# A change to a kernel

A Trainium2 kernel in raw Bass. Each change is traced through the code before it is run; then its result is given, and at the end why.

## The inputs

From the reference program:

~~~python
kernel_name = 'mk_adaln_d1_jaxref_r4_8f7cc7'
_drawn_inputs = setup_inputs
def setup_inputs(seed: int=0):
    np.random.seed(seed)
    _w = jnp.asarray
    def _L0_attn_setup():
        import jax, jax.numpy as jnp
        import numpy as np
        import math
        DIM = 256
        H = 16
        DK = DIM // H
        SEG = 128
        NN = 2
        DIL = 4
        B, L = (2, 2048)
        def _attn(q, k, v):
            scores = jnp.einsum('bshqd,bshkd->bshqk', q, k) / math.sqrt(q.shape[-1])
            a = jax.nn.softmax(scores, axis=-1)
            return jnp.einsum('bshqk,bshkd->bshqd', a, v)
        key = jax.random.key(seed)
        ks = jax.random.split(key, 9)
        scale = 1.0 / math.sqrt(DIM)
        def lin(k):
            return jax.random.normal(k, (DIM, DIM), jnp.float32) * scale
        return {'x': jax.random.normal(ks[0], (B, L, DIM), jnp.float32), 'Wq': lin(ks[1]), 'bq': jnp.zeros((DIM,), jnp.float32), 'Wk': lin(ks[2]), 'bk': jnp.zeros((DIM,), jnp.float32), 'Wv': lin(ks[3]), 'bv': jnp.zeros((DIM,), jnp.float32), 'Wo': lin(ks[4]), 'bo': jnp.zeros((DIM,), jnp.float32)}
    _L0_attn_in = _L0_attn_setup()
    def _L0_ffn_setup():
        import jax, jax.numpy as jnp
        import numpy as np
        B, N, D, E, R, K = (4, 512, 256, 8, 64, 2)
        key = jax.random.key(seed)
        ks = jax.random.split(key, 5)
        scale = 0.02
        return {'x': jax.random.normal(ks[0], (B, N, D), dtype=jnp.float32), 'gate_w': jax.random.normal(ks[1], (D, E), dtype=jnp.float32) * scale, 'Wu': jax.random.normal(ks[2], (E, D, R), dtype=jnp.float32) * scale, 'Wv': jax.random.normal(ks[3], (E, D, R), dtype=jnp.float32) * scale, 'Wo': jax.random.normal(ks[4], (E, R, D), dtype=jnp.float32) * scale}
    _L0_ffn_in = _L0_ffn_setup()
    _L0_c = _w((lambda *s: np.random.randn(*s).astype(np.float32) * 0.05)(8, 256))
    _L0_wmod = _w((lambda *s: np.random.randn(*s).astype(np.float32) * 0.05)(256, 6 * 256) * 256 ** (-0.5))
    _d = {'L0_attn_x': _L0_attn_in['x'], 'L0_attn_Wq': _L0_attn_in['Wq'], 'L0_attn_bq': _L0_attn_in['bq'], 'L0_attn_Wk': _L0_attn_in['Wk'], 'L0_attn_bk': _L0_attn_in['bk'], 'L0_attn_Wv': _L0_attn_in['Wv'], 'L0_attn_bv': _L0_attn_in['bv'], 'L0_attn_Wo': _L0_attn_in['Wo'], 'L0_attn_bo': _L0_attn_in['bo'], 'L0_ffn_gate_w': _L0_ffn_in['gate_w'], 'L0_ffn_Wu': _L0_ffn_in['Wu'], 'L0_ffn_Wv': _L0_ffn_in['Wv'], 'L0_ffn_Wo': _L0_ffn_in['Wo'], 'L0_c': _L0_c, 'L0_wmod': _L0_wmod}
    _x0 = _d['L0_attn_x']
    _d['L0_attn_x'] = jax.random.normal(jax.random.fold_in(jax.random.key(seed), 1), (8, 2048, 256), dtype=_x0.dtype)
    del _x0
    return _d
def setup_inputs(seed=0):
    import zlib
    import numpy as np
    out = dict(_drawn_inputs(seed))
    spreads = {'L0_attn_bq': (0.0, 0.8),
     'L0_attn_bk': (0.0, 0.8),
     'L0_attn_bv': (0.0, 0.1),
     'L0_attn_bo': (0.0, 0.332)}
    factors = {'L0_ffn_gate_w': 8.0, 'L0_ffn_Wu': 8.0, 'L0_ffn_Wv': 8.0, 'L0_ffn_Wo': 8.0}
    for name, (base, spread) in spreads.items():
        noise = np.random.default_rng([zlib.crc32(name.encode()), seed]).standard_normal(out[name].shape)
        drawn = base * np.exp(spread * noise) if base else spread * noise
        out[name] = jnp.asarray(drawn.astype(out[name].dtype))
    for name, factor in factors.items():
        out[name] = (out[name] * factor).astype(out[name].dtype)
    return out
~~~

## The kernel

This version passes the check below. Parts that the changes do not touch are left out, as marked.

~~~python
from contextlib import ExitStack
import concourse.bass as bass
from concourse import mybir
ALU = mybir.AluOpType
ACT = mybir.ActivationFunctionType
AX_X = mybir.AxisListType.X
F32 = mybir.dt.float32
F32R = mybir.dt.float32r
BF16 = mybir.dt.bfloat16
U32 = mybir.dt.uint32
P = 128
DIM = 256
CH = DIM // P
HEADS = 16
DK = DIM // HEADS
HP = HEADS // CH
DIL = 4
ND = P // DIL
NG = 5
NEXP, RANK = 8, 64
ER = NEXP * RANK
EPS = 1e-5
SLOTS = 12
STACK = 6 * DK
ROWS = STACK + 2 * SLOTS
Q_PARTS = [0, 0, 1, 0, 2, 1]
K_PARTS = [0, 1, 0, 2, 0, 1]
VW = DK + 1
RING = 4
PROBS = 4
CONST_LOADS = 32
SILU_READY = 1
GATES_READY = 15
SETUP_V = 42
ONEHOT_READY = 7
SETUP_P = 10
def view(ap, dims):
    return bass.AP(ap.tensor, ap.offset, [ap.ap[0]] + [list(d) for d in dims])
def wait(eng, sem, value):
    if not (isinstance(value, int) and value <= 0):
        eng.wait_ge(sem, value)
def wait_apart(eng, sem, value, passed):
    if not (isinstance(value, int) and value <= 0):
        eng.wait_ge(sem, value)
        eng.sem_inc(passed, 1)
def adaln_block(nc, x, wq, bq, wk, bk, wv, bv, wo, bo, gate_w, w_up, w_gate, w_down, c, wmod, out):
# ... lines 47 to 55 left out
    with ctx:
        def sb(name, shape, dt=F32):
            return ctx.enter_context(nc.sbuf_tensor(name, shape, dt))
        def sem(name):
            return ctx.enter_context(nc.semaphore(name))
        part_scr = nc.dram_tensor("part_scr", [RING, 2, P, 3, CH * 2 * P], BF16, kind="Internal").ap()
        vseg_words = ND * HEADS * VW
        v_scr = nc.dram_tensor("v_scr", [batches * (segs + 4), ND, HEADS * VW], F32, kind="Internal").ap()
        m_scr = nc.dram_tensor("m_scr", [RING, 2, NG, HEADS, 2, P], BF16, kind="Internal").ap()
        g_scr = nc.dram_tensor("g_scr", [batches, 3 * DIM], F32, kind="Internal").ap()
# ... lines 66 to 79 left out
        QS = sb("QS", [P, RING, HP, CH, 2 * P], BF16)
        KS = sb("KS", [P, RING, HP, CH, 2 * P], BF16)
        KD = sb("KD", [P, HP * CH, SLOTS, ND], BF16)
# ... lines 83 to 111 left out
        oT_hi = sb("oT_hi", [P, CH, 2 * P], F32R)
# ... lines 113 to 127 left out
        th = sb("th", [P, ER])
        s_act = sb("s_act", [P, 2, ER])
        y32 = sb("y32", [P, 2, DIM])
        sT_hi = sb("sT_hi", [P, 2, 4, P], F32R)
        sT_lo = sb("sT_lo", [P, 2, 4, P], F32R)
        gtmp = view(x_res[0:batches, 0, 0, 0:1], [(2 * DIM, 2), (1, 2 * DIM)])
        stage = view(KS[:, 0, 0, 0, 0:2 * P].bitcast(F32), [(1, 8192)])
        ps_m = [ctx.enter_context(nc.psum_tensor(f"ps_m{n}", [P, 512], F32)) for n in range(2)]
        ps_s = [ctx.enter_context(nc.psum_tensor(f"ps_s{n}", [P, 512], F32)) for n in range(2)]
        ps_o = [ctx.enter_context(nc.psum_tensor(f"ps_o{n}", [P, 512], F32)) for n in range(2)]
        ps_d = [ctx.enter_context(nc.psum_tensor(f"ps_d{n}", [P, 512], F32)) for n in range(2)]
        lgts = ps_d[0][:, 0:2 * NEXP]
        maxT = [ps_d[i][0:NG * HEADS, 0:P] for i in range(2)]
        const_in = sem("const_in")
        gates_out = sem("gates_out")
        pads_out = sem("pads_out")
        w_ready = sem("w_ready")
        setup_v = sem("setup_v")
        setup_p = sem("setup_p")
        setup_a = sem("setup_a")
        setup_t = sem("setup_t")
        x_loaded = sem("x_loaded")
        res_loaded = sem("res_loaded")
        part_out = [sem("qpart_out"), sem("kpart_out")]
        stack_in = [sem("q_stacked"), sem("k_stacked")]
# ... lines 153 to 160 left out
        oT_done = sem("oT_done")
        attn_done = sem("attn_done")
# ... lines 163 to 175 left out
        qk_evac = sem("qk_evac")
        qk_split = sem("qk_split")
        v_evac = sem("v_evac")
# ... lines 179 to 181 left out
        mT_evac = sem("mT_evac")
# ... lines 183 to 186 left out
        oT_evac = sem("oT_evac")
        oT_split = sem("oT_split")
# ... lines 189 to 201 left out
        s2_done = sem("s2_done")
        s3_done = sem("s3_done")
        sT_evac = sem("sT_evac")
        sT_split = sem("sT_split")
# ... lines 206 to 217 left out
        def on(pair):
            return not isinstance(pair, int) or 0 <= pair < pairs
        def done(pair):
            return min(max(pair + 1, 0), pairs) if isinstance(pair, int) else pair + 1
        def rows_of(t, pair):
            if isinstance(pair, int):
                return t[pair]
            return t[bass.ds(pair, 1)].rearrange("a p i d -> (a p) i d")
        def run_steps(eng, step):
            for p in range(-4, RING):
                step(p, p % RING)
            with eng.Fori(1, pairs // RING - 1) as it:
                for u in range(RING):
                    step(RING * it + u, u)
            for p in range(pairs - RING, pairs + 2):
                step(p, p % RING)
        def seq_of(pair):
            return pair >> seq_shift
        def v_slot(pair):
            return (pair + 2 * seq_of(pair)) * 2 + 2
        @block.sync
        def _(sp):
            loads = 0
            def const_load(dst, src):
                sp.dma_start(dst, src).then_inc(const_in, 16)
                return 1
            def staged(at, n):
                return stage[:, at:at + n]
# ... lines 246 to 282 left out
            def maxima(pair, u, i):
                wait_apart(sp, mT_evac, 2 * pair + i + 1, settled)
                sp.dma_start(m_scr[u, i].rearrange("g h a q -> (g h) a q"), mT[0:NG * HEADS, :, :]).then_inc(m_out, 16)
                wait_apart(sp, m_out, 16 * (2 * pair + i + 1), settled)
                wait_apart(sp, m_in[i], 32 * pair, settled)
                for a in range(2):
                    row = STACK + a * SLOTS + 2 * u + i
                    sp.dma_start(QS[row:row + NG, u, :, :, i * P:(i + 1) * P].rearrange("g j k q -> g (j k) q"),
                                 m_scr[u, i, :, :, a, :]).then_inc(m_in[i], 16)
            def stacks(pair, u, n):
                wait_apart(sp, part_out[n], 16 * (pair + 1), settled)
                wait_apart(sp, ss_done, 16 * (pair - RING + 1), settled)
                wait_apart(sp, stack_in[n], 96 * pair, settled)
                dst = (QS, KS)[n]
                for blk, part in enumerate((Q_PARTS, K_PARTS)[n]):
                    row = 3 * CH * 2 * P
                    src = bass.AP(part_scr.tensor, part_scr[u, n, 0, part, 0:1].offset,
                                  [[row, DK], [DK * row, HP], [1, CH * 2 * P]])
                    sp.dma_start(dst[blk * DK:(blk + 1) * DK, u, :, :, :].rearrange("c j k t -> c j (k t)"),
                                 src).then_inc(stack_in[n], 16)
            def step(p, u):
# ... lines 304 to 314 left out
                if on(p):
                    wait_apart(sp, v_out, 16 * done(p + 1), settled)
                    wait_apart(sp, vblk_done, 2 * p, settled)
                    sp.dma_start(v_dil[:, 1, :], neighbours(v_slot(p) + 1)).then_inc(vdil_in[1], 16)
                if on(p + 1):
                    wait_apart(sp, v_out, 16 * done(p + 2), settled)
                    wait_apart(sp, vblk_done, 2 * p + 1, settled)
                    sp.dma_start(v_dil[:, 0, :], neighbours(v_slot(p + 1))).then_inc(vdil_in[0], 16)
# ... lines 323 to 336 left out
                if on(p + 3):
                    wait_apart(sp, v_out, 16 * (p + 3), settled)
                    wait_apart(sp, v_evac, p + 4, settled)
                    at = v_slot(p + 3)
                    sp.dma_start(
                        bass.AP(v_scr.tensor, at * vseg_words, [[HEADS * VW, ND], [vseg_words, 2], [1, HEADS * VW]]),
                        v_own[0:P:DIL, a, :, :, :].rearrange("p i h w -> p i (h w)")).then_inc(v_out, 16)
            def neighbours(slot):
                return bass.AP(v_scr.tensor, (slot - 2) * vseg_words,
                               [[3 * vseg_words, 2], [HEADS * VW, 2 * ND], [1, HEADS * VW]])
# ... lines 347 to 353 left out
        def _(pe):
            def split_mm(dst, stat, mov, first, last):
                (s_hi, s_lo), (m_hi, m_lo) = stat, mov
                nc.tensor.matmul(dst, s_hi, m_hi, start=first, stop=False)
                nc.tensor.matmul(dst, s_hi, m_lo, start=False, stop=False)
                return nc.tensor.matmul(dst, s_lo, m_hi, start=False, stop=last)
            def w(at, n):
                return w_hi[:, at:at + n], w_lo[:, at:at + n]
# ... lines 362 to 371 left out
            for n, m in enumerate((2, 5)):
                for kk in range(CH):
                    mm = nc.tensor.matmul(ps_d[1][0:batches, n * DIM:(n + 1) * DIM], sT_c[:, kk, :],
                                          mods[:, kk, m * DIM:(m + 1) * DIM], start=(kk == 0), stop=(kk == CH - 1))
            mm.then_inc(setup_t, 1)
            pe.wait_ge(setup_v, SETUP_V)
            pe.wait_ge(setup_p, SETUP_P)
            def bank_left(p, last, *before):
                wait(pe, *last)
                if isinstance(p, int):
                    for use in before:
                        wait(pe, *use)
            def x_transposed(p, u):
                pe.wait_ge(ln1_done, p + 1)
                bank_left(p, (s2_done, 2 * done(p - 5)), (qk_evac, 2 * done(p - 1)))
                for k in range(CH):
                    for i in range(2):
                        mm = nc.tensor.transpose(ps_d[0][:, (2 * k + i) * P:(2 * k + i + 1) * P],
                                                 x_in[:, u % 2, i, k * P:(k + 1) * P], ident[:, :])
                mm.then_inc(xT_done, 1)
            def down(p, i):
                pe.wait_ge(sT_split, 2 * p + 2)
                if i == 0:
                    bank_left(p, (oT_split, done(p + 1)))
                for e in range(4):
                    mm = split_mm(ps_d[1][:, i * DIM:(i + 1) * DIM], (sT_hi[:, i, e, :], sT_lo[:, i, e, :]),
                                  w(4096 + e * DIM, DIM), e == 0, e == 3)
                if i == 1:
                    mm.then_inc(down_done, 1)
            def maxima_transposed(p, i):
                pe.wait_ge(mp_done, 2 * p + i + 1)
                dst = maxT[i]
                if i == 1:
                    bank_left(p, (sT_split, 2 * done(p - 2)), (v_evac, done(p + 2)), (oT_split, done(p - 2)))
                else:
                    bank_left(p, (attn_evac, done(p - 2)), (qk_evac, 2 * done(p + 2)))
                for a in range(2):
                    mm = nc.tensor.transpose(dst[:, a * 64:(a + 1) * 64].bitcast(BF16),
                                             mparts[:, a, :, :].rearrange("p g h -> p (g h)"), identb[:, :])
                mm.then_inc(mT_done, 1)
            def experts_transposed(p, i):
                pe.wait_ge(s3_done, 2 * p + i + 1)
                if i == 0:
                    pe.wait_ge(s1_done, 2 * p + 2)
                else:
                    pe.wait_ge(sT_split, 2 * p + 1)
                for e in range(4):
                    mm = nc.tensor.transpose(ps_d[1][:, e * P:(e + 1) * P], s_act[:, i, e * P:(e + 1) * P],
                                             ident[:, :])
                mm.then_inc(sT_done, 1)
            def project(p, n):
                pe.wait_ge(h_split, p + 1)
                if n == 1:
                    pe.wait_ge(qk_evac, 2 * p + 1)
                for k in range(CH):
                    for kk in range(CH):
                        mm = split_mm(ps_d[0][:, k * 2 * P:(k + 1) * 2 * P],
                                      w(512 * n + kk * DIM + k * P, P),
                                      (h_hi[:, kk, :], h_lo[:, kk, :]), kk == 0, kk == CH - 1)
                mm.then_inc(qkv_done, 1)
            def project_v(p):
                bank_left(p, (mT_evac, 2 * done(p - 3)), (sT_split, 2 * done(p - 5)), (v_evac, p))
                for i in range(2):
                    for kk in range(CH):
                        mm = split_mm(ps_d[1][:, i * DIM:(i + 1) * DIM],
                                      (h_hi[:, kk, i * P:(i + 1) * P], h_lo[:, kk, i * P:(i + 1) * P]),
                                      w(1024 + kk * DIM, DIM), kk == 0, kk == CH - 1)
                mm.then_inc(qkv_done, 1)
            def o_transposed(p):
                pe.wait_ge(osum_done, 2 * p + 2)
                bank_left(p, (v_evac, done(p + 4)), (mT_evac, 2 * done(p + 1)), (sT_split, 2 * done(p - 1)))
                for k in range(CH):
                    for i in range(2):
                        mm = nc.tensor.transpose(
                            ps_d[1][:, (2 * k + i) * P:(2 * k + i + 1) * P],
                            o_sum[:, i, k * HP:(k + 1) * HP, :].rearrange("p h c -> p (h c)"), ident[:, :])
                mm.then_inc(oT_done, 1)
            def project_out(p):
                pe.wait_ge(oT_split, p + 1)
                bank_left(p, (qk_evac, 2 * done(p + 4)), (mT_evac, 2 * done(p + 1)), (s2_done, 2 * done(p - 1)))
                for i in range(2):
                    for kk in range(CH):
                        mm = split_mm(ps_d[0][:, i * DIM:(i + 1) * DIM],
                                      (oT_hi[:, kk, i * P:(i + 1) * P], oT_lo[:, kk, i * P:(i + 1) * P]),
                                      w(1536 + kk * DIM, DIM), kk == 0, kk == CH - 1)
                mm.then_inc(attn_done, 1)
            def g_transposed(p):
                pe.wait_ge(ln2_done, p + 1)
                pe.wait_ge(mT_evac, min(2 * p + 5, 2 * pairs) if isinstance(p, int) else 2 * p + 5)
                for k in range(CH):
                    for i in range(2):
                        mm = nc.tensor.transpose(ps_d[0][:, (2 * k + i) * P:(2 * k + i + 1) * P],
                                                 xn2[:, i, k * P:(k + 1) * P], ident[:, :])
                mm.then_inc(gT_done, 1)
            def gate_logits(p):
                pe.wait_ge(g_evac, p + 1)
                for i in range(2):
                    for kk in range(CH):
                        mm = nc.tensor.matmul(lgts[:, i * NEXP:(i + 1) * NEXP], g32[:, kk, i * P:(i + 1) * P],
                                              gatew[:, kk, :], start=(kk == 0), stop=(kk == CH - 1))
                mm.then_inc(lg_done, 1)
            def experts_up(p, i, n):
                pe.wait_ge(g_split, p + 1)
                if i == 1:
                    pe.wait_ge((s1_done, s2_done)[n], 2 * p + 1)
                elif n == 0:
                    bank_left(p, (y_done, done(p - 1)), (oT_split, p + 1))
                else:
                    pe.wait_ge(lg_read, p + 1)
                for kk in range(CH):
                    mm = split_mm(ps_d[1 - n][:, :],
                                  (g_hi[:, kk, i * P:(i + 1) * P], g_lo[:, kk, i * P:(i + 1) * P]),
                                  w(2048 + 1024 * n + 512 * kk, ER), kk == 0, kk == CH - 1)
                mm.then_inc(uv_done, 1)
            def near_keys(rows, j, k, r):
                return view(KD[0:rows, 2 * j + k, r, 0:1], [(3 * ND, 2), (1, 2 * ND)])
            def scores_for_max(p, u, t):
                i, j = divmod(t, HP)
                if t == 0:
                    pe.wait_ge(stack_in[0], 96 * (p + 1))
                    pe.wait_ge(stack_in[1], 96 * (p + 1))
                    pe.wait_ge(kd_done, min(2 * p + 3, 2 * pairs) if isinstance(p, int) else 2 * p + 3)
                if t == HP:
                    pe.wait_ge(kd_done, 2 * done(p + 1))
                wait(pe, max_done, 16 * p + t - 1)
                bank = ps_m[t % 2]
                own = slice(i * P, (i + 1) * P)
                for k in range(CH):
# ... lines 500 to 502 left out
                    mm = nc.tensor.matmul(bank[:, (2 * k + 1) * P:(2 * k + 2) * P], q,
                                          near_keys(STACK, j, k, 2 * u + i), start=True, stop=True)
                mm.then_inc(sm_done, 1)
            def scores_for_exp(p, u, t):
                i, j = divmod(t, HP)
                if j == 0:
                    pe.wait_ge(m_in[i], 32 * (p + 1))
                wait(pe, exp_done, 16 * p + t - 1)
                bank = ps_s[t % 2]
                own = slice(i * P, (i + 1) * P)
                for k in range(CH):
# ... lines 514 to 516 left out
                    for half in range(2):
                        slot = 2 * u + i + 3 * half
                        mm = nc.tensor.matmul(
                            bank[half * 2 * ND:(half + 1) * 2 * ND, (2 * k + 1) * P:(2 * k + 2) * P],
                            KD[0:ROWS, 2 * j + k, slot:slot + 2, :].rearrange("p s n -> p (s n)"), q,
                            start=True, stop=True)
                mm.then_inc(ss_done, 1)
            def probs_times_v(p, u, t):
                i, j = divmod(t, HP)
                pe.wait_ge(exp_done, 16 * p + t + 1)
                if t == 0:
                    pe.wait_ge(v_evac, p + 1)
                if j == 0:
                    pe.wait_ge(vblk_done, 2 * p + i + 1)
                if t % 2 == 0:
                    wait(pe, norm_done, 8 * p + t // 2 - 1)
                bank = ps_o[t // 2 % 2]
                for k in range(CH):
                    at = (2 * (t % 2) + k) * NG * VW
                    pr = probs[:, t % PROBS, k, :, :]
                    nc.tensor.matmul(bank[:, at:at + 4 * VW], pr[:, 1, :],
                                     v_blk[:, i, k * HP + j, :, :].rearrange("p g w -> p (g w)"),
                                     start=True, stop=True)
                    mm = nc.tensor.matmul(bank[:, at + 4 * VW:at + NG * VW], pr[:, 0, :],
                                          v_own[:, u, i, k * HP + j, :], start=True, stop=True)
                mm.then_inc(av_done, 1)
            def step(p, u):
                for t in range(16):
                    if t == 1 and on(p + 3):
                        x_transposed(p + 3, (u + 3) % RING)
                    if t == 3 and on(p + 3):
                        project(p + 3, 0)
                    if t == 7 and on(p - 1):
                        project_out(p - 1)
                    if t == 9 and on(p + 1):
                        maxima_transposed(p + 1, 0)
                    if t == 10 and on(p - 1):
                        g_transposed(p - 1)
                    if t in (0, 2) and on(p - 2):
                        experts_transposed(p - 2, t // 2)
                    if t == 3 and on(p):
                        maxima_transposed(p, 1)
                    if t == 5 and on(p + 3):
                        project(p + 3, 1)
                    if t == 8 and on(p - 2):
                        down(p - 2, 1)
                    if t == 4 and on(p + 3):
                        project_v(p + 3)
                    if t >= 12 and on(p - 1):
                        experts_up(p - 1, (t - 12) // 2, t % 2)
                    if on(p):
                        scores_for_exp(p, u, t)
                    if on(p + 1):
                        scores_for_max(p + 1, (u + 1) % RING, t)
                    if t >= 2 and on(p):
                        probs_times_v(p, u, t - 2)
                    if t < 2 and on(p - 1):
                        probs_times_v(p - 1, (u + 3) % RING, t + 14)
                    if t == 5 and on(p - 1):
                        o_transposed(p - 1)
                    if t == 7 and on(p - 2):
                        down(p - 2, 0)
                    if t == 11 and on(p - 1):
                        gate_logits(p - 1)
            run_steps(pe, step)
        @block.scalar
        def _(act):
            act.wait_ge(const_in, 16 * CONST_LOADS)
            nc.scalar.activation(sT_c[:, :, :], cT[:, :, :], ACT.Tanh, scale=0.5).then_inc(setup_a, 1)
            act.wait_ge(setup_v, SILU_READY)
            nc.scalar.activation(sT_c[:, :, :], sT_c[:, :, :], ACT.Copy, scale=0.5).then_inc(setup_a, 1)
            act.wait_ge(setup_v, SETUP_V)
            def mod(n, k, pair):
                return modT[:, bass.ds((n * CH + k) * batches + seq_of(pair), 1)]
            def modulated(p, bank, n, full, high):
                for dst in (full, high):
                    for k in range(CH):
                        ins = nc.scalar.activation(dst[:, k, :], ps_d[bank][:, k * 2 * P:(k + 1) * 2 * P],
                                                   ACT.Identity, scale=mod(n, k, p), bias=mod(n + 1, k, p))
                return ins
            def near_copy(p, u, i):
                if i == 0:
                    act.wait_ge(stack_in[1], 96 * (p + 1))
                wait(act, ss_done, 16 * (p - 3) + 8 * i + 8)
                for slot in range((2 * u + i + 2) % 8, SLOTS, 8):
                    src = view(KS[0:STACK, u, 0, 0, i * P:i * P + 1], [(2 * P, HEADS), (DIL, ND)])
                    ins = nc.scalar.activation(KD[0:STACK, :, slot, :], src, ACT.Copy)
                ins.then_inc(kd_done, 1)
            def v_blocks(p, i):
                act.wait_ge(vdil_in[i], 16 * (p + 1))
                wait(act, av_done, 16 * (p - 1) + 8 * i + 8)
                for g in range(4):
                    rows = slice(g * ND, (g + 1) * ND)
                    ins = nc.scalar.activation(
                        v_blk[rows, i, :, g, 0:DK],
                        v_dil[rows, i, :].rearrange("p (h w) -> p h w", h=HEADS)[:, :, 0:DK], ACT.Copy)
                ins.then_inc(vblk_done, 1)
            def exps(p, t):
                act.wait_ge(ss_done, 16 * p + t + 1)
                wait(act, av_done, 16 * p + t - PROBS + 1)
                nc.scalar.activation(probs[:, t % PROBS, :, :, :].rearrange("p k n q -> p (k n q)"),
                                     ps_s[t % 2][:, :], ACT.Exp).then_inc(exp_done, 1)
            def max_evac(p, i):
                act.wait_ge(mT_done, 2 * p + i + 1)
                wait(act, m_out, 16 * (2 * p + i))
                nc.scalar.activation(mT[0:NG * HEADS, :, :].rearrange("p a q -> p (a q)"),
                                     maxT[i].bitcast(BF16), ACT.Copy).then_inc(mT_evac, 1)
            def qk_copy(p, n):
                act.wait_ge(qkv_done, 3 * p + 2 * n + 1)
                wait(act, qk_split, 2 * (p - 1) + n + 1)
                wait(act, part_out[n], 16 * p)
                scale = (0.25, 1.0)[n]
                for k in range(CH):
                    src = ps_d[0][:, k * 2 * P:(k + 1) * 2 * P]
                    nc.scalar.activation(qk32[:, n, k, :], src, ACT.Identity, scale=scale, bias=bqk[:, n, k:k + 1])
                    ins = nc.scalar.activation(parts[:, n, 0, k * 2 * P:(k + 1) * 2 * P], src, ACT.Identity,
                                               scale=scale, bias=bqk[:, n, k:k + 1])
                ins.then_inc(qk_evac, 1)
            def s_copy(p, i):
                act.wait_ge(sT_done, 2 * p + i + 1)
                wait(act, down_done, p)
                nc.scalar.activation(sT_hi[:, i, :, :].rearrange("p e t -> p (e t)"), ps_d[1][:, :],
                                     ACT.Copy).then_inc(sT_evac, 1)
            def tanh_u(p, i):
                act.wait_ge(uv_done, 4 * p + 2 * i + 1)
                wait(act, s1_done, 2 * p + i)
                nc.scalar.activation(th[:, :], ps_d[1][:, :], ACT.Tanh, scale=0.5).then_inc(th_done, 1)
            def step(p, u):
                for t in range(16):
                    if t in (0, 2) and on(p - 2):
                        s_copy(p - 2, t // 2)
                    if t == 1 and on(p + 3):
                        act.wait_ge(xT_done, p + 4)
                        wait(act, qkv_done, 3 * (p + 3))
                        modulated(p + 3, 0, 0, h32, h_hi).then_inc(h_evac, 1)
                    if t == 3 and on(p + 3):
                        qk_copy(p + 3, 0)
                    if t == 3 and on(p):
                        max_evac(p, 1)
                    if t == 5 and on(p + 3):
                        qk_copy(p + 3, 1)
                    if t == 9 and on(p + 1):
                        max_evac(p + 1, 0)
                    if t == 10 and on(p - 1):
                        act.wait_ge(gT_done, p)
                        wait(act, uv_done, 4 * (p - 1))
                        modulated(p - 1, 0, 2, g32, g_hi).then_inc(g_evac, 1)
                    if t in (12, 14) and on(p - 1):
                        tanh_u(p - 1, (t - 12) // 2)
                    if t == 13 and on(p - 1):
                        act.wait_ge(dlt_done, p)
                        nc.scalar.activation(ed[:, :], dlt[:, :], ACT.Exp).then_inc(ed_done, 1)
                    if on(p):
                        exps(p, t)
                    if t == 5 and on(p - 1):
                        act.wait_ge(oT_done, p)
                        wait(act, attn_done, p - 1)
                        nc.scalar.activation(oT_hi[:, :, :].rearrange("p k t -> p (k t)"), ps_d[1][:, :],
                                             ACT.Copy).then_inc(oT_evac, 1)
                    if t == 7 and on(p + 2):
                        near_copy(p + 2, (u + 2) % RING, 1)
                    if t == 6 and on(p):
                        v_blocks(p, 1)
                    if t == 11 and on(p + 1):
                        v_blocks(p + 1, 0)
                    if t == 14 and on(p + 3):
                        near_copy(p + 3, (u + 3) % RING, 0)
            run_steps(act, step)
        @block.vector
        def _(dve):
            setup = [0]
            def setup_inc(ins):
                ins.then_inc(setup_v, 1)
                setup[0] += 1
                dve.wait_ge(setup_v, setup[0])
# ... lines 692 to 733 left out
            assert setup[0] == SETUP_V, setup[0]
            def layer_norm_stats(src, st, mv, ve, free_sem, free_val, own, at, done):
                for i in range(2):
                    nc.vector.bn_stats(st[:, i, :], src(i)).then_inc(own, 1)
                wait_apart(dve, own, at + 2, settled)
                for i in range(2):
                    nc.vector.bn_aggr(mv[:, i, :], st[:, i, :]).then_inc(own, 1)
                dve.wait_ge(own, at + 4)
                wait(dve, free_sem, free_val)
                nc.vector.tensor_scalar(ve[:, :], mv[:, :, 1], EPS, None, ALU.add).then_inc(done, 1)
            def norm1_stats(p, u):
                dve.wait_ge(x_loaded, 16 * (p + 1))
                layer_norm_stats(lambda i: x_in[:, u % 2, i, :], st1, mv1, ve1, rs1_done, p, own_ln1, 4 * p, ln1_var)
            def norm1(p, u):
                dve.wait_ge(rs1_done, p + 1)
                for i in range(2):
                    ins = nc.vector.tensor_scalar(x_in[:, u % 2, i, :], x_in[:, u % 2, i, :], mv1[:, i, 0:1],
                                                  rs1[:, i:i + 1], ALU.subtract, ALU.mult)
                ins.then_inc(ln1_done, 1)
            def max_parts(p, i):
                dve.wait_ge(max_done, 16 * p + 8 * i + 8)
                wait(dve, mT_done, 2 * p + i)
                m = view(mx[:, i, 0, 0, 0:1], [(8, HEADS), (1, 8)])
                nc.vector.tensor_reduce(negm[:, 2, :], m[:, :, 0:4], AX_X, ALU.max, negate=True)
# ... lines 758 to 768 left out
            def maxima(p, t):
                i, j = divmod(t, HP)
                dve.wait_ge(sm_done, 16 * p + t + 1)
                if j == 0:
                    wait(dve, mp_done, 2 * p + i - 1)
                nc.vector.tensor_reduce(mx[:, i, j, :, :].rearrange("p k s -> p (k s)"),
                                        ps_m[t % 2][:, :].rearrange("p (s n) -> p s n", n=ND),
                                        AX_X, ALU.max).then_inc(max_done, 1)
            def normalise(p, n):
                dve.wait_ge(av_done, 16 * p + 2 * n + 2)
                i, jj = divmod(n, 4)
                if jj == 0:
                    wait(dve, osum_done, 2 * p + i)
                bank = ps_o[n % 2]
                r = rsum[:, n % 2, :]
                nc.vector.reciprocal(r, view(bank[:, DK:DK + 1], [(VW, 4 * NG)])).then_inc(own_nm, 1)
                dve.wait_ge(own_nm, 8 * p + n + 1)
                nc.vector.tensor_tensor(o_grp[:, 4 * jj:4 * jj + 4, :, :].rearrange("p h g c -> p (h g) c"),
                                        view(bank[:, 0:1], [(VW, 4 * NG), (1, DK)]),
                                        view(r, [(1, 4 * NG), (0, DK)]), ALU.mult).then_inc(norm_done, 1)
            def v_copy(p, u):
                dve.wait_ge(qkv_done, 3 * p + 2)
                wait(dve, av_done, 16 * (p - 3))
                nc.vector.tensor_tensor(v_own[:, u, :, :, 0:DK],
                                        ps_d[1][:, :].rearrange("p (i h c) -> p i h c", i=2, h=HEADS),
                                        view(bv_bc[:, 0:1], [(0, 2), (DK, HEADS), (1, DK)]),
                                        ALU.add).then_inc(v_evac, 1)
            def attn_out(p, u):
                dve.wait_ge(attn_done, p + 1)
                wait(dve, gT_done, p)
                dve.wait_ge(xb_done, p + 1)
                g = gates[:, u % 2, 0:DIM]
                nc.vector.tensor_tensor(xn2[:, :, :], ps_d[0][:, :].rearrange("p (i d) -> p i d", i=2),
                                        view(g, [(0, 2), (1, DIM)]), ALU.mult).then_inc(attn_evac, 1)
                dve.wait_ge(attn_evac, p + 1)
                nc.vector.tensor_tensor(x_res[:, u % 2, :, :], x_res[:, u % 2, :, :], xn2[:, :, :],
                                        ALU.add).then_inc(x1_done, 1)
            def norm2_stats(p, u):
                dve.wait_ge(x1_done, p + 1)
                layer_norm_stats(lambda i: x_res[:, u % 2, i, :], st2, mv2, ve2, rs2_done, p, own_ln2, 4 * p, ln2_var)
            def norm2(p, u):
                dve.wait_ge(rs2_done, p + 1)
                for i in range(2):
                    ins = nc.vector.tensor_scalar(xn2[:, i, :], x_res[:, u % 2, i, :], mv2[:, i, 0:1],
                                                  rs2[:, i:i + 1], ALU.subtract, ALU.mult)
                ins.then_inc(ln2_done, 1)
            def top_two(p):
                dve.wait_ge(lg_done, p + 1)
                nc.vector.tensor_copy(logits[:, :, :].rearrange("p i e -> p (i e)"),
                                      lgts).then_inc(lg_read, 1)
                wait_apart(dve, lg_read, p + 1, settled)
                for i in range(2):
                    nc.vector.max(top[:, i, :], logits[:, i, :]).then_inc(own_tt, 1)
                dve.wait_ge(own_tt, 9 * p + 2)
                nc.vector.tensor_tensor(dlt[:, :], top[:, :, 1], top[:, :, 0], ALU.subtract).then_inc(dlt_done, 1)
                for i in range(2):
                    nc.vector.max_index(topi[:, i, :], top[:, i, :], logits[:, i, :]).then_inc(own_tt, 1)
                dve.wait_ge(own_tt, 9 * p + 4)
                nc.vector.tensor_copy(topf[:, :, :], topi[:, :, 0:2]).then_inc(own_tt, 1)
            def expert_weights(p):
                dve.wait_ge(ed_done, p + 1)
                nc.vector.tensor_scalar(den[:, :], ed[:, :], 2.0, 2.0, ALU.mult, ALU.add).then_inc(own_tt, 1)
                dve.wait_ge(own_tt, 9 * p + 6)
                nc.vector.reciprocal(wsel[:, 0, :], den[:, :]).then_inc(own_tt, 1)
                dve.wait_ge(own_tt, 9 * p + 7)
                nc.vector.tensor_tensor(wsel[:, 1, :], wsel[:, 0, :], ed[:, :], ALU.mult).then_inc(own_tt, 1)
                dve.wait_ge(own_tt, 9 * p + 8)
                for i in range(2):
                    for n in range(2):
                        ins = nc.vector.tensor_scalar(wone[:, n, i, :], iota8[:, :], topf[:, i, n:n + 1],
                                                      wsel[:, n, i:i + 1], ALU.is_equal, ALU.mult)
                ins.then_inc(own_tt, 1)
                dve.wait_ge(own_tt, 9 * p + 9)
                wait(dve, s3_done, 2 * p)
                nc.vector.tensor_tensor(wexp[:, :, :], wone[:, 0, :, :], wone[:, 1, :, :], ALU.add).then_inc(w_done, 1)
            def gated_u(p, i):
                dve.wait_ge(th_done, 2 * p + i + 1)
                wait(dve, sT_done, 2 * (p - 1) + i + 1)
                nc.vector.scalar_tensor_tensor(out=s_act[:, i, :], in0=th[:, :], scalar=1.0, in1=ps_d[1][:, :],
                                               op0=ALU.add, op1=ALU.mult).then_inc(s1_done, 1)
            def gated_v(p, i):
                dve.wait_ge(s1_done, 2 * p + i + 1)
                dve.wait_ge(uv_done, 4 * p + 2 * i + 2)
                nc.vector.tensor_tensor(s_act[:, i, :], s_act[:, i, :], ps_d[0][:, :], ALU.mult).then_inc(s2_done, 1)
            def experts_out(p, u):
                dve.wait_ge(down_done, p + 1)
                wait(dve, res_done, p)
                nc.vector.tensor_tensor(y32[:, :, :], ps_d[1][:, :].rearrange("p (i d) -> p i d", i=2),
                                        view(gates[:, u % 2, DIM:DIM + 1], [(0, 2), (1, DIM)]),
                                        ALU.mult).then_inc(y_done, 1)
            def low_part(dst, full, high, done):
                nc.vector.tensor_tensor(dst, full, high.bitcast(F32), ALU.subtract).then_inc(done, 1)
            def flat(t):
                return t.rearrange("p k t -> p (k t)")
            def s_low(p, i):
                dve.wait_ge(sT_evac, 2 * p + i + 1)
                low_part(flat(sT_lo[:, i, :, :]), ps_d[1][:, :], flat(sT_hi[:, i, :, :]), sT_split)
            def step(p, u):
                for t in range(16):
                    if t == 0 and on(p - 2):
                        gated_v(p - 2, 1)
                    if t == 0 and on(p):
                        max_parts(p, 1)
                    if t in (0, 2) and on(p - 2):
                        s_low(p - 2, t // 2)
                    if t == 1 and on(p - 1):
                        normalise(p - 1, 7)
                    if t == 3 and on(p + 4):
                        norm1_stats(p + 4, u)
                    if t == 6 and on(p - 1):
                        dve.wait_ge(oT_evac, p)
                        low_part(flat(oT_lo[:, :, :]), ps_d[1][:, :], flat(oT_hi[:, :, :]), oT_split)
                    if t == 6 and on(p + 4):
                        norm1(p + 4, u)
                    if t == 7 and on(p - 1):
                        attn_out(p - 1, u + 1)
                    if t == 8 and on(p + 1):
                        max_parts(p + 1, 0)
                    if t == 8 and on(p - 1):
                        norm2_stats(p - 1, u + 1)
                    if t == 9 and on(p - 1):
                        norm2(p - 1, u + 1)
                    if t == 10 and on(p - 2):
                        experts_out(p - 2, u)
                    if t == 11 and on(p - 1):
                        dve.wait_ge(g_evac, p)
                        low_part(flat(g_lo[:, :, :]), flat(g32[:, :, :]), flat(g_hi[:, :, :]), g_split)
                    if t == 5 and on(p + 3):
                        v_copy(p + 3, (u + 3) % RING)
                    if t == 12 and on(p - 1):
                        top_two(p - 1)
                    if t in (13, 15) and on(p - 1):
                        gated_u(p - 1, (t - 13) // 2)
                    if t == 14 and on(p - 1):
                        gated_v(p - 1, 0)
                        expert_weights(p - 1)
                    if t in (4, 12) and on(p):
                        normalise(p, (t - 4) // 2)
                    if on(p + 1):
                        maxima(p + 1, t)
                    if t >= 5 and t % 2 and t != 11 and on(p):
                        normalise(p, (t - 3) // 2)
            run_steps(dve, step)
        @block.gpsimd
        def _(pool):
            nc.gpsimd.memset(v_blk[:, :, :, :, :], 0.0).then_inc(setup_p, 1)
            nc.gpsimd.memset(onehot[:, :], 0.0).then_inc(setup_p, 1)
            nc.gpsimd.memset(ident[:, :], 0.0).then_inc(setup_p, 1)
            nc.gpsimd.memset(identb[:, :], 0.0).then_inc(setup_p, 1)
            nc.gpsimd.memset(neg_half[:, :], -0.5).then_inc(setup_p, 1)
            pool.wait_ge(setup_p, 5)
# ... lines 920 to 933 left out
            def qk_parts(p, n):
                pool.wait_ge(qk_evac, 2 * p + n + 1)
                x32 = qk32[:, n, :, :].rearrange("p k t -> p (k t)")
                high, mid, low = (parts[:, n, s, :] for s in range(3))
                at = 2 * (2 * p + n)
                nc.gpsimd.tensor_tensor(x32, x32, high, ALU.subtract).then_inc(own_qk, 1)
                wait_apart(pool, own_qk, at + 1, settled)
                nc.gpsimd.tensor_scalar(mid, x32, 1.0, 0.0, ALU.mult, ALU.add).then_inc(own_qk, 1)
                pool.wait_ge(own_qk, at + 2)
                nc.gpsimd.tensor_tensor(low, x32, mid, ALU.subtract).then_inc(qk_split, 1)
            def sum_groups(p, i):
                pool.wait_ge(norm_done, 8 * p + 4 * i + 4)
                wait(pool, oT_done, p)
                at = 2 * (2 * p + i)
                o = o_grp
# ... lines 949 to 956 left out
            def flat(t):
                return t[:, :, :].rearrange("p k t -> p (k t)")
            def expert_weight(p, i):
                pool.wait_ge(s2_done, 2 * p + i + 1)
                pool.wait_ge(w_done, p + 1)
                nc.gpsimd.tensor_tensor(s_act[:, i, :].rearrange("p (e r) -> p e r", e=NEXP),
                                        s_act[:, i, :].rearrange("p (e r) -> p e r", e=NEXP),
                                        view(wexp[:, i, 0:1], [(1, NEXP), (0, RANK)]),
                                        ALU.mult).then_inc(s3_done, 1)
            def last_sum(p, u):
                pool.wait_ge(y_done, p + 1)
                nc.gpsimd.tensor_tensor(x_res[:, u % 2, :, :], x_res[:, u % 2, :, :], y32[:, :, :],
                                        ALU.add).then_inc(res_done, 1)
            def inv_std(ve, rs, var, p, done):
                pool.wait_ge(var, p + 1)
                nc.gpsimd.tensor_tensor(rs[:, :], ve[:, :], neg_half[:, :], ALU.pow).then_inc(done, 1)
            def step(p, u):
                for t in range(16):
                    if t == 0 and on(p - 2):
                        expert_weight(p - 2, 1)
                    if t == 1 and on(p + 3):
                        pool.wait_ge(h_evac, p + 4)
                        wait(pool, qkv_done, 3 * (p + 3))
                        nc.gpsimd.tensor_tensor(flat(h_lo), flat(h32), flat(h_hi).bitcast(F32),
                                                ALU.subtract).then_inc(h_split, 1)
# ... lines 982 to 1002 left out
_INS = ["L0_attn_x", "L0_attn_Wq", "L0_attn_bq", "L0_attn_Wk", "L0_attn_bk", "L0_attn_Wv", "L0_attn_bv",
        "L0_attn_Wo", "L0_attn_bo", "L0_ffn_gate_w", "L0_ffn_Wu", "L0_ffn_Wv", "L0_ffn_Wo", "L0_c", "L0_wmod"]
_OUTS = [((8, 2048, 256), "float32")]
def kernel(**inputs):
# ... lines 1007 to 1012 left out
    for name in _INS:
        a = _np.ascontiguousarray(inputs[name])
        arrays[f"in_{name}_dram"] = a
        args.append(nc.dram_tensor(f"in_{name}_dram", a.shape, _mybir.dt.from_np(a.dtype), kind="ExternalInput").ap())
    for i, (shape, dtype) in enumerate(_OUTS):
        dt = _mybir.dt.from_np(_np.dtype(dtype))
        args.append(nc.dram_tensor(f"out_{i}_dram", shape, dt, kind="ExternalOutput").ap())
# ... lines 1020 to 1024 left out
~~~

## The check

Each version is built for the chip and then run in the instruction-level simulator with its race detector on. The run must end, and the outputs must be finite and agree with the reference within bounds. A version can fail by a data race, a semaphore race, a deadlock, NaN or inf, wrong values, a read of memory that it has not written, or a refusal by the build. The simulator fills memory that was never written with NaN and refuses most reads of bytes that still belong to an earlier tile. The race detector takes semaphore waits and drains, with what follows from them, as order. Queue order serves between TensorE's matmuls and transposes, except in the row-tile case below; on another engine it does not order a compute instruction's write after an earlier compute instruction's read, whatever the distance. It also counts as data races, when nothing orders them, two engines on one PSUM bank and 32-partition quadrant, reads included; two matmuls from different row tiles of one tiling mode into one bank and quadrant; and two Pool instructions in which different Q7 cores both read or both write the same 16 partitions, the cores being counted from each operand's start partition. A wait on an engine's compute instruction covers its earlier compute instructions. Most reads of SBUF or PSUM bytes last written under another tensor's name are refused, padding included.

## Change 1, to the kernel above

~~~diff
--- before.py
+++ after.py
@@ -137,7 +137,7 @@
         ps_o = [ctx.enter_context(nc.psum_tensor(f"ps_o{n}", [P, 512], F32)) for n in range(2)]
         ps_d = [ctx.enter_context(nc.psum_tensor(f"ps_d{n}", [P, 512], F32)) for n in range(2)]
         lgts = ps_d[0][:, 0:2 * NEXP]
-        maxT = [ps_d[i][0:NG * HEADS, 0:P] for i in range(2)]
+        maxT = ps_d[0][0:NG * HEADS, 0:P]
         const_in = sem("const_in")
         gates_out = sem("gates_out")
         pads_out = sem("pads_out")
@@ -400,13 +400,13 @@
                     mm.then_inc(down_done, 1)
             def maxima_transposed(p, i):
                 pe.wait_ge(mp_done, 2 * p + i + 1)
-                dst = maxT[i]
                 if i == 1:
-                    bank_left(p, (sT_split, 2 * done(p - 2)), (v_evac, done(p + 2)), (oT_split, done(p - 2)))
+                    bank_left(p, (qk_evac, 2 * done(p + 3) - (1 if on(p + 3) else 0)),
+                              (s2_done, 2 * done(p - 2)))
                 else:
                     bank_left(p, (attn_evac, done(p - 2)), (qk_evac, 2 * done(p + 2)))
                 for a in range(2):
-                    mm = nc.tensor.transpose(dst[:, a * 64:(a + 1) * 64].bitcast(BF16),
+                    mm = nc.tensor.transpose(maxT[:, a * 64:(a + 1) * 64].bitcast(BF16),
                                              mparts[:, a, :, :].rearrange("p g h -> p (g h)"), identb[:, :])
                 mm.then_inc(mT_done, 1)
             def experts_transposed(p, i):
@@ -422,7 +422,7 @@
             def project(p, n):
                 pe.wait_ge(h_split, p + 1)
                 if n == 1:
-                    pe.wait_ge(qk_evac, 2 * p + 1)
+                    bank_left(p, (mT_evac, 2 * done(p - 3)), (qk_evac, 2 * p + 1))
                 for k in range(CH):
                     for kk in range(CH):
                         mm = split_mm(ps_d[0][:, k * 2 * P:(k + 1) * 2 * P],
@@ -430,7 +430,7 @@
                                       (h_hi[:, kk, :], h_lo[:, kk, :]), kk == 0, kk == CH - 1)
                 mm.then_inc(qkv_done, 1)
             def project_v(p):
-                bank_left(p, (mT_evac, 2 * done(p - 3)), (sT_split, 2 * done(p - 5)), (v_evac, p))
+                bank_left(p, (sT_split, 2 * done(p - 5)), (oT_split, done(p - 5)), (v_evac, p))
                 for i in range(2):
                     for kk in range(CH):
                         mm = split_mm(ps_d[1][:, i * DIM:(i + 1) * DIM],
@@ -439,7 +439,7 @@
                 mm.then_inc(qkv_done, 1)
             def o_transposed(p):
                 pe.wait_ge(osum_done, 2 * p + 2)
-                bank_left(p, (v_evac, done(p + 4)), (mT_evac, 2 * done(p + 1)), (sT_split, 2 * done(p - 1)))
+                bank_left(p, (v_evac, done(p + 4)), (sT_split, 2 * done(p - 1)))
                 for k in range(CH):
                     for i in range(2):
                         mm = nc.tensor.transpose(
@@ -544,8 +544,6 @@
                 for t in range(16):
                     if t == 1 and on(p + 3):
                         x_transposed(p + 3, (u + 3) % RING)
-                    if t == 3 and on(p + 3):
-                        project(p + 3, 0)
                     if t == 7 and on(p - 1):
                         project_out(p - 1)
                     if t == 9 and on(p + 1):
@@ -554,8 +552,8 @@
                         g_transposed(p - 1)
                     if t in (0, 2) and on(p - 2):
                         experts_transposed(p - 2, t // 2)
-                    if t == 3 and on(p):
-                        maxima_transposed(p, 1)
+                    if t == 5 and on(p - 1):
+                        o_transposed(p - 1)
                     if t == 5 and on(p + 3):
                         project(p + 3, 1)
                     if t == 8 and on(p - 2):
@@ -572,8 +570,10 @@
                         probs_times_v(p, u, t - 2)
                     if t < 2 and on(p - 1):
                         probs_times_v(p - 1, (u + 3) % RING, t + 14)
-                    if t == 5 and on(p - 1):
-                        o_transposed(p - 1)
+                    if t == 3 and on(p + 3):
+                        project(p + 3, 0)
+                    if t == 4 and on(p):
+                        maxima_transposed(p, 1)
                     if t == 7 and on(p - 2):
                         down(p - 2, 0)
                     if t == 11 and on(p - 1):
@@ -620,7 +620,7 @@
                 act.wait_ge(mT_done, 2 * p + i + 1)
                 wait(act, m_out, 16 * (2 * p + i))
                 nc.scalar.activation(mT[0:NG * HEADS, :, :].rearrange("p a q -> p (a q)"),
-                                     maxT[i].bitcast(BF16), ACT.Copy).then_inc(mT_evac, 1)
+                                     maxT.bitcast(BF16), ACT.Copy).then_inc(mT_evac, 1)
             def qk_copy(p, n):
                 act.wait_ge(qkv_done, 3 * p + 2 * n + 1)
                 wait(act, qk_split, 2 * (p - 1) + n + 1)
@@ -649,10 +649,11 @@
                         act.wait_ge(xT_done, p + 4)
                         wait(act, qkv_done, 3 * (p + 3))
                         modulated(p + 3, 0, 0, h32, h_hi).then_inc(h_evac, 1)
-                    if t == 3 and on(p + 3):
-                        qk_copy(p + 3, 0)
-                    if t == 3 and on(p):
-                        max_evac(p, 1)
+                    if t == 5 and on(p - 1):
+                        act.wait_ge(oT_done, p)
+                        wait(act, attn_done, p - 1)
+                        nc.scalar.activation(oT_hi[:, :, :].rearrange("p k t -> p (k t)"), ps_d[1][:, :],
+                                             ACT.Copy).then_inc(oT_evac, 1)
                     if t == 5 and on(p + 3):
                         qk_copy(p + 3, 1)
                     if t == 9 and on(p + 1):
@@ -668,11 +669,10 @@
                         nc.scalar.activation(ed[:, :], dlt[:, :], ACT.Exp).then_inc(ed_done, 1)
                     if on(p):
                         exps(p, t)
-                    if t == 5 and on(p - 1):
-                        act.wait_ge(oT_done, p)
-                        wait(act, attn_done, p - 1)
-                        nc.scalar.activation(oT_hi[:, :, :].rearrange("p k t -> p (k t)"), ps_d[1][:, :],
-                                             ACT.Copy).then_inc(oT_evac, 1)
+                    if t == 3 and on(p + 3):
+                        qk_copy(p + 3, 0)
+                    if t == 4 and on(p):
+                        max_evac(p, 1)
                     if t == 7 and on(p + 2):
                         near_copy(p + 2, (u + 2) % RING, 1)
                     if t == 6 and on(p):
@@ -875,7 +875,7 @@
                         normalise(p - 1, 7)
                     if t == 3 and on(p + 4):
                         norm1_stats(p + 4, u)
-                    if t == 6 and on(p - 1):
+                    if t == 5 and on(p - 1):
                         dve.wait_ge(oT_evac, p)
                         low_part(flat(oT_lo[:, :, :]), ps_d[1][:, :], flat(oT_hi[:, :, :]), oT_split)
                     if t == 6 and on(p + 4):
@@ -893,8 +893,6 @@
                     if t == 11 and on(p - 1):
                         dve.wait_ge(g_evac, p)
                         low_part(flat(g_lo[:, :, :]), flat(g32[:, :, :]), flat(g_hi[:, :, :]), g_split)
-                    if t == 5 and on(p + 3):
-                        v_copy(p + 3, (u + 3) % RING)
                     if t == 12 and on(p - 1):
                         top_two(p - 1)
                     if t in (13, 15) and on(p - 1):
@@ -904,6 +902,8 @@
                         expert_weights(p - 1)
                     if t in (4, 12) and on(p):
                         normalise(p, (t - 4) // 2)
+                    if t == 4 and on(p + 3):
+                        v_copy(p + 3, (u + 3) % RING)
                     if on(p + 1):
                         maxima(p + 1, t)
                     if t >= 5 and t % 2 and t != 11 and on(p):
~~~

### Trace

1. Hunks in diff order.
 - `maxT` becomes one view, `ps_d[0][0:80, 0:P]`; ps_d[1] no longer holds maxima.
 - `maxima_transposed`: for i == 1 the waits become qk_evac and s2_done; dst is bank ps_d[0].
 - `project(p, 1)`: mT_evac is added before qk_evac.
 - `project_v`: sT_split becomes the leading wait, oT_split is added, mT_evac removed.
 - `o_transposed`: mT_evac removed.
 - PE step: project(p+3,0) moves to the end of t=3, maxima_transposed(p,1) to the end of t=4, o_transposed(p-1) to the start of t=5.
 - Scalar: `max_evac` reads the one view; qk_copy(p+3,0) goes after exps at t=3, max_evac(p,1) after exps at t=4, the oT copy before qk_copy(p+3,1) at t=5.
 - Vector: the oT low part moves from t=6 to t=5; v_copy(p+3) moves to t=4, after `normalise(p, 0)`.

2. New bank timelines in step p, from the printed PE order. ps_d[0]: x_transposed(p+3) t1, project(p+3,0) t3, maxima_transposed(p,1) t4, project(p+3,1) t5, project_out(p-1) t7, maxima_transposed(p+1,0) t9, g_transposed(p-1) t10, gate_logits t11, experts_up n=1 at t13 and t15. ps_d[1]: experts_transposed t0 and t2, project_v(p+3) t4, o_transposed(p-1) t5, down t7 and t8, experts_up n=0 at t12 and t14.
 Each neighbouring pair needs the reader of the former to finish, since PE writing while another engine reads the same bank and quadrant is a collision by the Trainium skill's PSUM page.

3. Does maxima_transposed(p,1) wait for qk_copy(p+3,0)? The value is `2 * done(p + 3) - (1 if on(p + 3) else 0)`. At p=10 this is 2*14-1 = 27. `qk_copy(13, 0)` is increment 2*13+1 = 27. It matches. `on` of a loop expression is True, and loop steps run from 4 to pairs-5 (59 with 64 pairs), so p+3 is valid there. At p=60 it gives 127, the copy of pair 63, n=0. At p=61 it is 128, already complete; the last ps_d[0] reader is then gated_v(59,1), and `(s2_done, 2 * done(p - 2))` is 120 = 2*59+2. At p=0: qk_evac 7, s2_done 0.

4. Does project(p+3,1) overwrite maxima not yet copied? Its parameter is q=p+3 and `(mT_evac, 2 * done(p - 3))` gives 2(p+1). `max_evac(p, 1)` brings mT_evac to 2p+2, as max_evac(p,0) came at t=9 one step earlier. Equal. For steps -3 to -1 the value is 0 and is skipped; then the integer branch waits `(qk_evac, 2 * p + 1)`, which is what is needed with no maxima in between. In the loop qk_evac is not waited again, but PE has already waited for it in maxima_transposed.

5. project_out(p-1) at t7: qk_evac 2*done(p+3) covers the second q/k copy. In the tail, p=61, no project ran, so maxima_transposed(61,1) is the last writer: `(mT_evac, 2 * done(p + 1))` with parameter 60 gives 124 = 2*61+2. That wait was already there and now guards the right bank. At p=64 it gives 128, already met.

6. maxima_transposed(p+1,0) at t9: attn_evac done(p-1) covers project_out's reader. At step 0 attn_evac is 0, but qk_evac 2*done(3)=8 covers project(3,1). At step -1 it is 6, for pair 2. g_transposed(p-1) waits mT_evac 2p+3, the copy of (p+1,0). x_transposed(3) at step 0 names no mT_evac; `scores_for_exp(0, u, 0)` at t=0 precedes it and waits m_in[0] 32, which follows m_out and mT_evac 1. That orders it.

7. ps_d[1]: project_v(q=p+3) waits sT_split 2*done(p-2); at p=10 that is 18 = s_low(8,1). Its ps_d[1] readers of t0 and t2 (s_copy, then s_low) are both covered, because s_low waits sT_evac. At steps 0 and 1 no experts_transposed has run; v_evac q = 3 and 4 covers the previous project_v. Step 2 has sT_split 2 and a previous experts_up whose readers PE waited for through `s1_done, 2 * p + 2`.

8. o_transposed(p-1): v_evac done(p+3), at p=10, is 14, equal to v_copy(13). In the tail, p=61, project_v is absent; sT_split 2*done(59)=120 covers experts_transposed(59,1). The removed mT_evac guarded maxima in ps_d[1], which no longer go there. down(p-2,0) at t7 waits oT_split done(p-1), after both readers of oT.

9. Is there a cycle at t=3..5? PE t3 end: project(p+3,0), needing h_split, which comes from t=1. Scalar t3 after exps: qk_copy(p+3,0), needing qk_split 2(p+2)+1 and part_out 16(p+3), both of pair p+2. PE t4: project_v, scores (exp_done 16p+3, max_done 16(p+1)+3), probs_times_v(p,2) with norm_done 8p, which is normalise(p-1,7) at t1; then maxima_transposed waits mp_done 2p+2 from `max_parts(p, 1)` at Vector t0 (its increment is left out). Scalar t4: exps(p,4) needs ss_done 16p+5, issued before those transposes, then max_evac with m_out 16(2p+1). No backward edge.

10. Vector t4: normalise(p,0) needs av_done 16p+2, from probs_times_v(p,1) at PE t3. v_copy needs qkv_done 3(p+3)+2; project order is still 0, v, 1, so the count is project_v's at t4. `wait(dve, av_done, 16 * (p - 3))` is 16p, done at PE t1. PE t5 o_transposed needs v_evac from there and osum_done 2p. Scalar t5 copy needs oT_done p, then Vector t5 low part needs oT_evac p, all before any t=5 score. No cycle in the printed lines.

11. Where does Pool place sum_groups(p-1,1)? That order is left out. It would have to precede qk_parts(p+3,1), whose qk_evac now comes after the oT copy. Its input norm_done 8p is ready from Vector t1. The unseen line stays unguessed; the SP placement of `maxima` and `stacks` is likewise partly left out.

12. WAR on moved writes. oT_hi: attn_done p-1 follows PE's wait for oT_split p-1, so the earlier matmuls and the low-part read are covered. oT_lo: oT_evac inherits that attn_done. v_own: av_done 16p covers the last PE reads of the slot, and vblk_done and vdil_in before them cover the v_out DMA. parts and qk32: own waits unchanged. mT: m_out. mparts: mT_done is later now, but the next max_parts(p+1,0) runs at t=8.

13. Is the transpose into ps_d[0] legal and harmless to accumulation? 80 partitions and 128 fp32 columns bitcast to bf16 match the earlier form. It clears the bank's written bits, but project(p+3,0) is complete and project(p+3,1) starts its own groups with `start=True`. No open group is lost.

14. Forecast: every ps_d hand-over checked has a matching wait in prologue, loop and tail, and printed queues advance. The riskiest new access is maxima_transposed(p,1) into ps_d[0] between the two projections, closed by qk_evac 2p+7 before it and mT_evac 2p+2 after it. Remaining doubt lies in Pool's unseen order against the earlier o_transposed. A pass is expected.

Verdict before the run: it passes the check (chance of passing: 87 in 100).

### Result

The version passed the check.

## Why change 1 passed

A near version deadlocked:

~~~text
DeadlockException: Deadlock detected!
simulate(): machine quiescent with 6 timeline(s) still parked — deadlock:
  Core 0: DVE waits for PE, PE waits for DVE.
  The program has branches, so an instruction said to be still to come may never run.
  Core 0: DVE is stuck at I-9264 (EventSemaphore, just before kernel.py:792): qkv_done (Sem122) is 13 and must be >= 14. PE I-1976 (Matmult, kernel.py:359) would add 1, but comes 12 instructions after I-1964, where PE is stuck; 22 more instructions would add to it.
[cut]
~~~

From that version to this one:

~~~diff
--- before.py
+++ after.py
@@ -431,5 +431,5 @@
                 mm.then_inc(qkv_done, 1)
             def project_v(p):
-                bank_left(p, (sT_split, 2 * done(p - 5)), (oT_split, done(p - 4)), (v_evac, p))
+                bank_left(p, (sT_split, 2 * done(p - 5)), (oT_split, done(p - 5)), (v_evac, p))
                 for i in range(2):
                     for kk in range(CH):
~~~

The easiest place to break is the leading part of `project_v(p + 3)`. It runs at t == 4, while `o_transposed(p - 1)` is now at t == 5. The passing line asks for `(oT_split, done(p - 5))`. `bank_left` applies this only for integer pairs.

Take step 1, where project_v gets pair 4. The value is done(-1) = 0, so nothing is waited for. At step 3 it gets pair 6 and asks for 2, which the t == 5 low part of step 2 supplied.

The near version asked for `done(p - 4)`. For pair 4 that is done(0) = 1, the low part of pair 0. It needs `o_transposed(0)`, later on the same PE queue.

The message fits. DVE waits for qkv_done 14, which is v_copy's 3*4 + 2, and the value is 13 after `project(4, 0)`. I-1976 is 12 instructions after I-1964. project_v issues 2*2*3 = 12 matmuls, so PE is stuck on the wait just before them.

In the loop only sT_split 2(p - 1) is waited for. It comes from `s_low(p - 2, 1)`, after the low part of pair p - 2 on DVE. By the check's statement that a wait on an engine's compute instruction covers its earlier compute instructions, that bank hand-over is ordered too. The deciding rule, that a queue cannot wait for its own later instruction, comes from the code's order and the message.

On a chip. No chip run of this version is shown, and a pass in the simulator leaves that open.

The trace in hindsight. The forecast was right. 

Steps 3 to 5 close the new use of ps_d[0]: qk_evac 2p + 7 before the maxima and mT_evac 2p + 2 after them, recounted and correct. Steps 8 to 10 close the moved o_transposed and v_copy.

The thinnest place is the one the near version broke. Step 1 lists the added oT_split wait, but step 7 evaluates only sT_split and v_evac. Step 9 passes over project_v's own waits, so done(-1) = 0 at pair 4 was not worked out.

Step 11 left the placement of `sum_groups` and part of SP's order open as unseen. The result settles that doubt for the simulator only.

To carry over. When a producer is moved after a consumer on one queue, evaluate each added semaphore wait at the first step where its value is above zero, and check that its increment does not depend on a later instruction of that same queue.
